# A change to a kernel

A Trainium2 kernel in Tile. Each change is traced through the code before it is run; then its result is given, and at the end why.

## The inputs

From the reference program:

~~~python
kernel_name = 'mk_perceiver_d2_seqx_r4_0c5ecc'
~~~

The reference program's inputs, by name, type and shape:

~~~text
x: float32 [16, 64, 256]
ctx_768: float32 [16, 1601, 192]
L0_xattn_wq: float32 [256, 256]
L0_xattn_bq: float32 [256]
L0_xattn_wk: float32 [192, 256]
L0_xattn_bk: float32 [256]
L0_xattn_wv: float32 [192, 256]
L0_xattn_bv: float32 [256]
L0_xattn_wo: float32 [256, 256]
L0_xattn_bo: float32 [256]
L0_attn_norm_w: float32 [256]
L0_attn_Wq: float32 [256, 1024]
L0_attn_Wkv: float32 [256, 1024]
L0_attn_Wout: float32 [512, 256]
L0_attn_q_gamma: float32 [16, 64]
L0_attn_k_gamma: float32 [8, 64]
L0_ffn_w1: float32 [256, 1024]
L0_ffn_b1: float32 [1024]
L0_ffn_w2: float32 [1024, 256]
L0_ffn_b2: float32 [256]
L1_xattn_Wq: float32 [256, 512]
L1_xattn_Wk: float32 [192, 512]
L1_xattn_Wv: float32 [192, 512]
L1_xattn_Wo: float32 [512, 256]
L1_xattn_bo: float32 [256]
L1_attn_t_k: float32 [256, 256]
L1_attn_t_v: float32 [256, 256]
L1_attn_t_q: float32 [256, 256]
L1_attn_W1: float32 [64, 256]
L1_attn_b1: float32 [64]
L1_attn_W2: float32 [256, 64]
L1_attn_b2: float32 [256]
L1_ffn_ln_gamma: float32 [256]
L1_ffn_ln_beta: float32 [256]
L1_ffn_router_w: float32 [8, 256]
L1_ffn_gate_up_w: float32 [8, 1536, 256]
L1_ffn_down_w: float32 [8, 256, 768]
L1_ffn_shared_gate_up_w: float32 [512, 256]
L1_ffn_shared_down_w: float32 [256, 256]
~~~

## The kernel

This version passes the check below. Parts that the changes do not touch are left out, as marked.

~~~python
import math
from contextlib import ExitStack
import concourse.bass as bass
import concourse.tile as tile
from concourse import mybir
from concourse._compat import with_exitstack
from concourse.bass_utils import run_bass_kernel_spmd
from concourse.masks import make_identity
F32 = mybir.dt.float32
I32 = mybir.dt.int32
BF16 = mybir.dt.bfloat16
AF = mybir.ActivationFunctionType
ALU = mybir.AluOpType
AX = mybir.AxisListType
PSUM = bass.MemoryType.PSUM
P = 128
B, N, D = 16, 64, 256
NT = B * N // P
S, DC = 1601, 192
# ... lines 20 to 22 left out
SP = NCH * P
# ... lines 24 to 27 left out
NE, FE, FS = 8, 768, 256
WE = 2 * 2 * FE + FE // P * D
CAP = B * N
SPARE = NE * CAP
BLOCKS = 15
XW = D + 2
# ... lines 34 to 40 stand in the diff
    -2.10102402082508e-06,
    -5.69250639462346e-05,
    -7.34990630326855e-04,
    -2.95459980854025e-03,
    -1.60960333262415e-02,
# ... lines 46 to 55 left out
class Perceiver:
    def __init__(self, tc, ctx, a, out):
        self.tc, self.nc, self.a, self.out = tc, tc.nc, a, out
        self.pool = ctx.enter_context(tc.tile_pool(name="resident", bufs=1))
        self.small = ctx.enter_context(tc.tile_pool(name="small", bufs=4))
        self.turn = 0
    def evacuate(self, out, in_):
        self.turn += 1
        if self.turn % 2:
            self.nc.vector.tensor_copy(out, in_)
        else:
            self.nc.scalar.copy(out, in_)
    def load(self, pool, shape, src, tag):
        t = pool.tile(shape, F32, tag=tag, name=tag)
        self.nc.sync.dma_start(t, src)
        return t
    def token_tiles(self):
        return [self.pool.tile([P, D], F32, tag=f"xn{t}", name=f"xn{t}") for t in range(NT)]
    def transposed_tiles(self):
        return [
            self.pool.tile([P, 2, 512], F32, tag=f"xt{h}", name=f"xt{h}") for h in range(2)
        ]
    def inverse_root(self, out, in_):
        self.nc.scalar.activation(in_, in_, AF.Sqrt)
        self.nc.vector.reciprocal(out, in_)
    def layernorm(self, src, out):
        nc = self.nc
        mv = self.small.tile([P, NT, 2], F32, tag="mv", name="mv", bufs=2)
        for t in range(NT):
            st = self.small.tile([P, 6], F32, tag="st", name="st")
            nc.vector.bn_stats(st, src[t])
            nc.vector.bn_aggr(mv[:, t, :], st)
        var = self.small.tile([P, NT], F32, tag="var", name="var", bufs=2)
        nc.vector.tensor_scalar(var, mv[:, :, 1], LN_EPS, None, ALU.add)
        rs = self.small.tile([P, NT], F32, tag="rs", name="rs", bufs=2)
        self.inverse_root(rs, var)
        for t in range(NT):
            nc.vector.tensor_scalar(
                out[t], src[t], mv[:, t, 0:1], rs[:, t : t + 1], ALU.subtract, ALU.mult
            )
    def transpose(self, psum, src, out, scale=None, bias=None):
        nc = self.nc
        for h in range(2):
            for c in range(2):
                ps = psum.tile([P, 512], F32, tag="tr", name="tr")
                for i in range(4):
                    nc.tensor.transpose(
                        ps[:, i * P : (i + 1) * P], src[4 * h + i][:, c * P : (c + 1) * P], self.ident
                    )
                to = out[h][:, c, :]
                if scale is not None and bias is not None:
                    nc.vector.tensor_scalar(
                        to, ps, scale[:, c : c + 1], bias[:, c : c + 1], ALU.mult, ALU.add
                    )
                elif scale is not None:
                    nc.vector.tensor_scalar(to, ps, scale[:, c : c + 1], None, ALU.mult)
                elif bias is not None:
                    nc.vector.tensor_scalar(to, ps, bias[:, c : c + 1], None, ALU.add)
                else:
                    self.evacuate(to, ps)
    def add_rows(self, row):
        for t in range(NT):
            self.nc.gpsimd.tensor_tensor(self.x[t], self.x[t], self.rows[:, row, :], ALU.add)
    def accumulate(self, ps, pairs):
        n = len(pairs)
        for i, (lhsT, rhs) in enumerate(pairs):
            self.nc.tensor.matmul(ps, lhsT, rhs, start=i == 0, stop=i == n - 1)
    def start(self):
        nc, a, pool = self.nc, self.a, self.pool
        self.x = []
        for t in range(NT):
            xt = pool.tile([P, D], F32, tag=f"x{t}", name=f"x{t}")
            nc.sync.dma_start(xt, a["x"][t * P : (t + 1) * P, :])
            self.x.append(xt)
        self.cols = self.load(pool, [P, C_END], a["cols"], "cols")
        self.ident = pool.tile([P, P], F32, tag="ident", name="ident")
        make_identity(nc, self.ident)
        self.rows = pool.tile([P, 3, D], F32, tag="rows", name="rows")
# ... lines 134 to 141 left out
        self.wo = self.load(pool, [P, 2, D], a["x0_wo"].rearrange("(k p) n -> p k n", p=P), "wd")
    def cross0(self):
        nc, tc, a = self.nc, self.tc, self.a
        units = 2 * B
        with ExitStack() as ctx:
            sb = ctx.enter_context(tc.tile_pool(name="c0", bufs=2))
            one = ctx.enter_context(tc.tile_pool(name="c0q", bufs=1))
            ps_s = ctx.enter_context(tc.tile_pool(name="c0s", bufs=1, space=PSUM))
# ... lines 150 to 153 left out
            mask = one.tile([P, 2], F32, tag="mask", name="mask")
# ... lines 155 to 177 left out
                    ps = ps_p.tile([P, 512], F32, tag="tr", name="kv")
# ... lines 179 to 203 left out
                made = [ps_p.tile([P, 512], F32, tag="tr", name="kv") for _ in parts]
# ... lines 205 to 227 left out
                made = [ps_p.tile([P, 4, P], F32, tag="tr", name="kv") for _ in groups]
# ... lines 229 to 255 left out
            def scores(u, pp, n, later):
                lo, hi = SCORES[n]
                s = ps_s.tile([P, 2, 512], F32, tag="s", name="s")
                for i in range(2):
                    r = slice(32 * (2 * pp + i), 32 * (2 * pp + i) + 32)
                    nc.tensor.matmul(
                        s[:, i, : hi - lo],
                        q[u % 2][r, u // 2, :],
                        kts[u % 3][r, lo:hi],
                        start=True,
                        stop=True,
                    )
                later()
                if n == 0:
                    mxs[u, pp] = self.small.tile([P, 2, 4], F32, tag="mx", name="mx")
                nc.vector.tensor_reduce(
                    mxs[u, pp][:, :, n : n + 1], s[:, :, : hi - lo], AX.X, ALU.max
                )
            def maxima(u, pp):
                nm = self.small.tile([P, 2], F32, tag="nm", name="nm")
                nc.vector.tensor_reduce(nm, mxs.pop((u, pp)), AX.X, ALU.max, negate=True)
                to = parts[pp][:, 2 * pp : 2 * pp + 2, :]
# ... lines 278 to 289 left out
            def weights_fill(u, pp, n):
                lo, hi = CHUNKS[n]
                w = ps_s.tile([P, 2, 4, P], F32, tag="w", name="w")
                rows = [slice(32 * j, 32 * j + 32) for j in (2 * pp, 2 * pp + 1)]
# ... lines 294 to 314 left out
            def weights_exp(u, pp, n, w):
                lo, hi = CHUNKS[n]
                if (u, n) not in pts:
                    pts[u, n] = sb.tile([P, 4, 4, P], F32, tag="pt", name="pt", bufs=3)
                nc.scalar.activation(
                    pts[u, n][:, 2 * pp : 2 * pp + 2, : hi - lo, :], w[:, :, : hi - lo, :], AF.Exp
                )
            def weigh(u, n):
                if n == 0:
                    os[u] = ps_s.tile([P, P], F32, tag="o", name="o")
                lo, hi = CHUNKS[n]
                pt, vt = pts.pop((u, n)), vts[u % 2]
                for k in range(lo, hi):
                    w = chunk_rows(k)
                    for e in range(2):
                        for j in range(4):
                            nc.tensor.matmul(
                                os[u][32 * j : 32 * j + 32, e * N : (e + 1) * N],
                                vt[:w, k, 2 * j + e, :],
                                pt[:w, j, k - lo, e * N : (e + 1) * N],
# ... lines 335 to 338 left out
                if n == 3:
                    sums[u] = sb.tile([P, P], F32, tag="os", name="os")
                    nc.scalar.copy(sums[u], os.pop(u))
            def finish(u):
                b, c = u // 2, u % 2
                ps = ps_s.tile([P, 4, 32], F32, tag="x", name="x")
                nc.tensor.transpose(ps.rearrange("p j d -> p (j d)"), sums.pop(u), self.ident)
                den = self.small.tile([P, 4], F32, tag="den", name="den")
                nc.vector.reciprocal(den, ps[:, :, 16])
                to = att[b // 2][N * (b % 2) : N * (b % 2) + N, c * P : (c + 1) * P]
                to = to.rearrange("p (j e d) -> p j e d", j=4, e=2)
                for e in range(2):
                    r = slice(N * e, N * e + N)
                    nc.vector.tensor_tensor(
                        to[:, :, e, :],
                        ps[r, :, :16],
# ... lines 355 to 360 stand in the diff
            with tc.manual_schedule():
                load(0)
                load(1)
                for t in range(-4, 8 * units + 13):
                    made = []
                    def fill(t=t, made=made):
                        if d := due(t, 10):
                            u, m = d
                            made.append((u, (m + 1) % 2, m // 2))
                            made.append(weights_fill(*made[0]))
                    if d := due(t, 0):
                        scores(d[0], d[1] % 2, d[1] // 2, fill)
                    else:
                        fill()
                    if made:
                        weights_exp(*made[0], made[1])
# ... lines 377 to 382 left out
                            maxima(d[0], pp)
                        if (d := due(t, 8 + pp)) and d[1] == 0:
                            maxima_by_row(d[0], pp)
                    if (d := due(t, 20)) and d[1] == 0:
# ... lines 387 to 401 stand in the diff
        self.skv = self.load(
# ... lines 403 to 598 stand in the diff
        self.yk = self.load(pool, [P, 4, D], a["x1_wkt"].rearrange("(k p) n -> p k n", p=P), "wb")
        self.yv = self.load(
            pool, [DH, 2, 512], a["x1_wv"].rearrange("(k p) n -> p k n", p=DH), "wc"
        )
        self.yo = self.load(pool, [P, 4, D], a["x1_wo"].rearrange("(k p) n -> p k n", p=P), "wd")
    def cross1(self, ps_m, scan, early):
        nc, tc, a = self.nc, self.tc, self.a
        units = 4 * B
        with ExitStack() as ctx:
            sb = ctx.enter_context(tc.tile_pool(name="c1", bufs=2))
            one = ctx.enter_context(tc.tile_pool(name="c1q", bufs=1))
            ps_s = ctx.enter_context(tc.tile_pool(name="c1s", bufs=2, space=PSUM))
            ps_w = ctx.enter_context(tc.tile_pool(name="c1w", bufs=2, space=PSUM))
# ... lines 612 to 621 stand in the diff
                rest = sb.tile([P, SA], F32, tag="ctr", name="ctr")
                nc.sync.dma_start(main, a["ctx_m"][b, :, :S])
                nc.sync.dma_start(rest, a["ctx_r"][b])
                cts[b] = main, rest
                full = (NCH - 1) * P
                nc.sync.dma_start(
                    cns[b % 2][:, : NCH - 1, :DC],
                    a["ctx"][b, :full, :].rearrange("(k p) d -> p k d", p=P),
                )
                nc.sync.dma_start(cns[b % 2][: S - full, NCH - 1, :DC], a["ctx"][b, full:, :])
            def queries(t):
                tok = slice((t % 4) * P, (t % 4 + 1) * P)
                m = ps_m.tile([P, 4, P], F32, tag="tr", name="m")
                for c in range(4):
                    self.accumulate(
                        m[:, c, :],
                        [
                            (self.yq[:, k, c * P : (c + 1) * P], xt[t // 4][:, k, tok])
# ... lines 640 to 642 left out
                qts[t] = sb.tile([P, 4, P], F32, tag="qt", name="qt")
                self.evacuate(qts[t], m)
            def queries_by_width(t, h):
                if h == 0:
                    qws[t] = sb.tile([P, 2, 2, 8, N], F32, tag="qw", name="qw")
                r = slice((h % 2) * 64, (h % 2) * 64 + 64)
                m = ps_m.tile([P, 2, P], F32, tag="tr", name="m")
                for i in range(2):
                    nc.tensor.matmul(
                        m[:, i, :],
                        self.yk[r, h // 2, i * P : (i + 1) * P],
                        qts[t][r, h // 2, :],
# ... lines 655 to 668 left out
            def scores_main(v):
                ss[v] = [ps_s.tile([P, 2, 512], F32, tag="s", name=f"s{n}") for n in range(2)]
# ... lines 671 to 678 left out
            def scores_rest(v):
                for n, (lo, hi) in enumerate(PARTS):
                    r = slice((n % 2) * 64, (n % 2) * 64 + 64)
                    at = 0 if n < 2 else 401
# ... lines 683 to 689 left out
            def weights(v):
                s0, s1 = ss.pop(v)
                mx = self.small.tile([P, 2], F32, tag="mx", name="mx")
# ... lines 693 to 702 left out
            def transposed(v, n):
                if n == 0:
                    pts[v] = sb.tile([P, NCH, P], F32, tag="pt", name="pt")
# ... lines 706 to 712 left out
                copy = nc.scalar.copy if n % 2 else nc.vector.tensor_copy
                copy(pts[v][:w, ks[0] : ks[-1] + 1, :], t[:w, : len(ks), :])
            def weigh(v):
                pt, cn = pts.pop(v), cns[v // 4 % 2]
# ... lines 717 to 724 left out
                den = self.small.tile([P, 1], F32, tag="den1", name="den1")
# ... lines 726 to 728 left out
            def sums_by_width(v):
                b, j = divmod(v, 4)
                if v % 8 == 0:
                    uts[b // 2] = sb.tile([DH, 2, 8, 2, N], F32, tag="ut", name="ut")
                m = ps_m.tile([DH, 2, P], F32, tag="tr", name="m")
                for i in range(2):
                    nc.tensor.transpose(m[:, i, :], us[v][:, i * DH : (i + 1) * DH], self.ident)
                for i in range(2):
                    self.evacuate(
                        uts[b // 2][:, i, 2 * j : 2 * j + 2, b % 2, :],
                        m[:, i, :].rearrange("p (e q) -> p e q", e=2),
                    )
            def values(t):
                m = ps_m.tile([P, 4, P], F32, tag="tr", name="m")
# ... lines 743 to 753 left out
                ats[t] = sb.tile([P, 4, P], F32, tag="at", name="at")
                self.evacuate(ats[t], m)
            def output(t):
                m = ps_m.tile([P, D], F32, tag="tr", name="m")
                self.accumulate(m, [(ats[t][:, k, :], self.yo[:, k, :]) for k in range(4)])
                nc.vector.tensor_tensor(self.x[t], m, self.x[t], ALU.add)
                scan.ready = t + 1
# ... lines 761 to 826 left out
        def psum(name):
            return ps_m.tile([P, 512], F32, tag="tr", name=name)
# ... lines 829 to 831 left out
            var = self.small.tile([P, 1], F32, tag="var1", name="var1")
            nc.vector.tensor_scalar(var, mv[:, 1:2], LN_EPS, None, ALU.add)
            xs = sb.tile([P, D], F32, tag="xs", name="xs")
# ... lines 835 to 978 left out
        xt = self.xt
        before = one.tile([P, P], F32, tag="before", name="before")
# ... lines 981 to 991 left out
        def psum(name):
            return ps_m.tile([P, 512], F32, tag="tr", name=name)
# ... lines 994 to 996 left out
            var = self.small.tile([P, 1], F32, tag="var1", name="var1")
# ... lines 998 to 1023 left out
            at = sb.tile([P, NE], F32, tag="at", name="at")
# ... lines 1025 to 1042 left out
    def moments(self, t):
        st = self.small.tile([P, 6], F32, tag="st", name="st")
        self.nc.vector.bn_stats(st, self.x[t])
        mv = self.small.tile([P, 2], F32, tag="mv1", name="mv1")
        self.nc.vector.bn_aggr(mv, st)
        return mv
    def normalized(self, to, t, mv, var):
        rs = self.small.tile([P, 1], F32, tag="rs1", name="rs1")
        self.inverse_root(rs, var)
        for xs in to:
            self.nc.vector.tensor_scalar(xs, self.x[t], mv[:, 0:1], rs, ALU.subtract, ALU.mult)
    def counted(self, pool, name, pattern, by, base=0):
        shape = [P] + [n for _, n in pattern]
        i = pool.tile(shape, I32, tag=f"{name}i", name=f"{name}i")
        self.nc.gpsimd.iota(i, pattern, base=base, channel_multiplier=by)
# ... lines 1058 to 1072 left out
        x, x2, p, q = (sb.tile([P, N], F32, tag=f"erf{n}", name=f"erf{n}")[r] for n in range(4))
# ... lines 1074 to 1101 left out
        def tile_of(name, shape, dtype=F32):
            return one.tile(shape, dtype, tag=name, name=name)
        shape = [P, NE, NE - 1]
        steps = self.counted(one, "steps", [[P, NE - 1]], 0, P)
        more = tile_of("more", shape)
# ... lines 1107 to 1120 left out
        shape = [P, BLOCKS, NE]
# ... lines 1122 to 1129 left out
        e, at = tile_of("blocke", [P, BLOCKS]), tile_of("blockat", [P, BLOCKS])
# ... lines 1131 to 1138 left out
        both = tile_of("blocks", [P, 2, BLOCKS], I32)
# ... lines 1140 to 1142 left out
    def experts(self, shared, rows, scan):
        nc, tc, xt, a = self.nc, self.tc, self.xt, self.a
        with ExitStack() as ctx:
            sb = ctx.enter_context(tc.tile_pool(name="mo", bufs=2))
            weights = ctx.enter_context(tc.tile_pool(name="wm", bufs=4))
            one = ctx.enter_context(tc.tile_pool(name="mo1", bufs=1))
# ... lines 1149 to 1157 left out
                hid = sb.tile([P, 2, 512], F32, tag="hids", name="hids")[:, :, :n]
# ... lines 1159 to 1182 left out
                xs[j] = sb.tile([P, XW], F32, tag="xs", name="xs", bufs=4)
                nc.sync.dma_start(xs[j], src)
            def turn(j):
                m = ps_m.tile([P, 512], F32, tag="tr", name="xst")
# ... lines 1187 to 1192 left out
            def hidden(j):
                gu = ws[j][:, : 4 * FE].rearrange("p (k n) -> p k n", k=2)
                hids[j] = sb.tile([P, 6, P], F32, tag="hid", name="hid")
                for i in range(3):
                    ps = ps_g.tile([P, 4, P], F32, tag="g", name="g")
                    for n in range(4):
                        lo = (n // 2) * FE + (2 * i + n % 2) * P
                        self.accumulate(
                            ps[:, n, :],
                            [(gu[:, k, lo : lo + P], xst[j][:, k, :]) for k in range(2)],
                        )
                    sg = sb.tile([P, 2, P], F32, tag="sg", name="sg")
                    nc.scalar.activation(sg, ps[:, :2, :], AF.Silu)
                    nc.vector.tensor_tensor(hids[j][:, 2 * i : 2 * i + 2, :], ps[:, 2:, :], sg, ALU.mult)
            def output(j):
                dn = ws[j][:, 4 * FE :].rearrange("p (k n) -> p k n", n=D)
                ps = ps_y.tile([P, D], F32, tag="y", name="y")
                self.accumulate(ps, [(hids[j][:, k, :], dn[:, k, :]) for k in range(6)])
                y = sb.tile([P, D], F32, tag="ys", name="ys")
                nc.vector.tensor_scalar(y, ps, xs[j][:, D + 1 :], None, ALU.mult)
                to = sb.tile([P, 1], I32, tag="to", name="to")
                nc.vector.tensor_copy(to, xs[j][:, D : D + 1])
                nc.gpsimd.indirect_dma_start(
                    self.out, bass.IndirectOffsetOnAxis(to, 0), y, None, compute_op=ALU.add
                )
            def load(j, table):
# ... lines 1219 to 1221 left out
                elif j < NE + BLOCKS:
                    n = j - NE
                    at = nc.sync.value_load(table[0:1, 0, n : n + 1], min_val=0, max_val=SPARE)
# ... lines 1225 to 1248 left out
    def gates(self, sb, logits, to):
# ... lines 1250 to 1263 left out
        less, den, gap, e2, g1 = (narrow(n) for n in ("less", "dene", "gap", "e2", "g1"))
# ... lines 1265 to 1267 left out
        nc.scalar.activation(probs, logits, AF.Exp, bias=less)
        top2, hot2 = largest(2, others)
        both = wide("both")
        nc.vector.tensor_tensor(both, hot1, hot2, ALU.add)
        nc.vector.tensor_reduce(den, probs, AX.X, ALU.add)
        nc.scalar.activation(gap, top2, AF.Exp, bias=less)
        nc.vector.reciprocal(den, den)
        nc.vector.scalar_tensor_tensor(gap, gap, -1.0, den, ALU.add, ALU.mult)
        nc.scalar.activation(e2, gap, AF.Exp)
        nc.vector.tensor_scalar(g1, e2, 1.0, None, ALU.add)
        nc.vector.reciprocal(to[0], g1)
        nc.vector.tensor_tensor(to[1], e2, to[0], ALU.mult)
        return (hot1, hot2), both
class Beside:
    def __init__(self, net, steps, inputs):
        self.net, self.ready = net, 0
        net.stepped = net.turned = 0
# ... lines 1285 to 1287 left out
    def go_on(self, long=False, behind=2):
        there = self.ready, self.net.stepped
# ... lines 1290 to 1304 left out
    def turn(self, tiles):
        while self.net.turned < tiles:
# ... lines 1307 to 1311 left out
def perceiver_kernel(ctx: ExitStack, tc: tile.TileContext, a: dict, out: bass.AP):
    net = Perceiver(tc, ctx, a, out)
    net.start()
    net.load_cross0()
    dram = ctx.enter_context(tc.tile_pool(name="rows", bufs=1, space=bass.MemoryType.DRAM))
    rows = dram.tile([SPARE + P, XW], F32, tag="rows", name="rows")
    with tc.tile_pool(name="w0", bufs=1) as weights:
# ... lines 1319 to 1326 stand in the diff
    net.load_steps(one)
# ... lines 1328 to 1334 stand in the diff
def layout(i):
    import numpy as np
    def columns(name):
        return i[name].reshape(-1, P).T
    def expert(gu, dn):
        parts = [
            w.transpose(0, 2, 1).reshape(len(w), -1, P, w.shape[1]).transpose(0, 2, 1, 3)
            for w in (gu, dn)
        ]
        return np.concatenate([w.reshape(len(w), P, -1) for w in parts], axis=2)
    cols = [
        columns(n)
        for n in (
            "L0_xattn_bq",
            "L0_xattn_bk",
            "L0_xattn_bv",
            "L0_attn_norm_w",
            "L0_ffn_b1",
            "L1_ffn_ln_gamma",
# ... lines 1354 to 1359 stand in the diff
        for m in range(2)
    ]
    arrays = {
        "x": i["x"].reshape(B * N, D),
        "ctx": i["ctx_768"],
        "ctx_m": ctx_t[:, :P, :SP],
        "ctx_h": np.concatenate([ctx_t[:, P:, :HALF], ctx_t[:, P:, HALF:]], axis=1),
        "ctx_r": np.concatenate(rest, axis=1),
        "cols": np.concatenate(cols, axis=1),
        "rows": np.concatenate([i["L0_xattn_bo"], i["L0_ffn_b2"], i["L1_xattn_bo"]]),
        "x0_wq": i["L0_xattn_wq"],
# ... lines 1371 to 1380 stand in the diff
        "x1_wkt": np.concatenate([i["L1_xattn_Wk"].T, i["L1_xattn_Wk"].T[:, P:]], axis=1),
        "x1_wv": i["L1_xattn_Wv"],
        "x1_wo": i["L1_xattn_Wo"],
        "t_kt": i["L1_attn_t_k"].T,
        "t_vt": i["L1_attn_t_v"].T,
# ... lines 1386 to 1388 left out
        "t_w2t": np.concatenate([i["L1_attn_W2"].T, i["L1_attn_b2"][None]]),
# ... lines 1390 to 1394 left out
    return {k: np.ascontiguousarray(v) for k, v in arrays.items()}
def kernel(**inputs):
    import concourse.bacc as bacc
    import numpy as np
    nc = bacc.Bacc("TRN2", target_bir_lowering=False, num_devices=1)
    arrays = layout({k: np.asarray(v) for k, v in inputs.items()})
    a = {
        k: nc.dram_tensor(f"in_{k}", v.shape, mybir.dt.from_np(v.dtype), kind="ExternalInput").ap()
# ... lines 1403 to 1408 left out
    return r.results[0]["out"][: B * N].reshape(B, N, D)
~~~

## The check

Each version is built for the chip and then run in the instruction-level simulator with its race detector on. The run must end, and the outputs must be finite and agree with the reference within bounds. A version can fail by a data race, a semaphore race, a deadlock, NaN or inf, wrong values, a read of memory that it has not written, or a refusal by the build. The simulator fills memory that was never written with NaN and refuses most reads of bytes that still belong to an earlier tile. Tile gives a tile its slot at its first write; tiles of one tag take their slots in the order in which the code first writes them, while other ready work may be reordered; a deadlock over slots is found when the kernel is built.

## Change 1, to the kernel above

~~~diff
--- before.py
+++ after.py
@@ -34,7 +34,7 @@
 LN_EPS = 1e-5
 RMS_EPS = 2.0**-23
 F32_MAX = 3.4028234663852886e38
-C_BQ, C_BK, C_BV, C_NORM, C_B1, C_GAMMA, C_BETA, C_END = 0, 2, 4, 6, 8, 16, 18, 20
+C_BQ, C_BK, C_BV, C_NORM, C_B1, C_GAMMA, C_BETA, C_GQ, C_GK, C_END = 0, 2, 4, 6, 8, 16, 18, 20, 28, 32
 ERF_P = [
     -2.72614225801306e-10,
     2.77068142495902e-08,
@@ -355,6 +355,19 @@
                         den[r, :].unsqueeze(2).to_broadcast([N, 4, 16]),
                         ALU.mult,
                     )
+            ats = {}
+            def sums_by_width(t):
+                ps = ps_p.tile([P, 2, P], F32, tag="tr", name="kv")
+                for c in range(2):
+                    nc.tensor.transpose(ps[:, c, :], att[t][:, c * P : (c + 1) * P], self.ident)
+                ats[t] = sb.tile([P, 2, P], F32, tag="at", name="at", bufs=1)
+                for c in range(2):
+                    bias = self.cols[:, C_BV + c : C_BV + c + 1]
+                    nc.vector.tensor_scalar(ats[t][:, c, :], ps[:, c, :], bias, None, ALU.add)
+            def output(t):
+                ps = ps_p.tile([P, D], F32, tag="tr", name="kv")
+                self.accumulate(ps, [(ats[t][:, k, :], self.wo[:, k, :]) for k in range(2)])
+                nc.vector.tensor_tensor(self.x[t], ps, self.x[t], ALU.add)
             def due(t, first, period=1):
                 u, m = divmod(t - first, 8)
                 return (u, m) if 0 <= u < units and m % period == 0 else None
@@ -387,15 +400,15 @@
                         finish(d[0])
                     if d := due(t, 13, 2):
                         weigh(d[0], d[1] // 2)
+                    n, m = divmod(t - 45, 32)
+                    if 0 <= n and m == 0:
+                        sums_by_width(n)
+                    if 0 <= n and m == 2:
+                        output(n)
                     if t % 16 == 4 and 20 <= t < 16 * B - 12:
                         load(t // 16 + 1)
-            at = self.transposed_tiles()
-            self.transpose(ps_p, att, at, bias=self.cols[:, C_BV : C_BV + 2])
-            for t in range(NT):
-                ps = ps_p.tile([P, D], F32, tag="tr", name="tr")
-                cols = slice((t % 4) * P, (t % 4 + 1) * P)
-                self.accumulate(ps, [(at[t // 4][:, k, cols], self.wo[:, k, :]) for k in range(2)])
-                nc.vector.tensor_tensor(self.x[t], ps, self.x[t], ALU.add)
+                sums_by_width(NT - 1)
+                output(NT - 1)
     def load_self(self, pool):
         nc, a = self.nc, self.a
         self.sq = self.load(pool, [P, 2, 1024], a["s_wq"].rearrange("(k p) n -> p k n", p=P), "sq")
@@ -403,196 +416,264 @@
             pool, [P, 2, 1024], a["s_wkv"].rearrange("(k p) n -> p k n", p=P), "skv"
         )
         self.so = self.load(pool, [P, 4, D], a["s_wo"].rearrange("(k p) n -> p k n", p=P), "so")
-        self.gam = pool.tile([P, 1536], F32, tag="gam", name="gam")
-        nc.gpsimd.dma_start(self.gam, a["gam"].partition_broadcast(P))
-        nc.vector.tensor_scalar(self.gam, self.gam, 1.0, 8.0, ALU.add, ALU.mult)
         self.f1 = self.load(pool, [P, 2, 1024], a["f_w1"].rearrange("(k p) n -> p k n", p=P), "f1")
         self.f2 = self.load(pool, [P, 8, D], a["f_w2"].rearrange("(k p) n -> p k n", p=P), "f2")
-    def self_attention(self):
+    def middle(self):
         nc, tc = self.nc, self.tc
+        H = 8
         with ExitStack() as ctx:
             sb = ctx.enter_context(tc.tile_pool(name="sa", bufs=2))
             one = ctx.enter_context(tc.tile_pool(name="sa1", bufs=1))
+            ps_q = ctx.enter_context(tc.tile_pool(name="saq", bufs=3, space=PSUM))
+            ps_m = ctx.enter_context(tc.tile_pool(name="sam", bufs=5, space=PSUM))
             mask = one.tile([P, N], F32, tag="mask", name="mask")
-            nc.gpsimd.memset(mask, 0.0)
-            stack = one.tile([P, N], F32, tag="stack", name="stack")
-            nc.vector.tensor_tensor(stack, self.ident[:, :N], self.ident[:, N:], ALU.add)
-            for g in range(2):
-                r = slice(g * N, g * N + N)
+            nc.gpsimd.memset(mask, 1.0)
+            for b in range(2):
+                r = slice(b * N, b * N + N)
                 nc.gpsimd.affine_select(
                     out=mask[r, :],
                     in_=mask[r, :],
-                    pattern=[[-1, N]],
+                    pattern=[[1, N]],
                     compare_op=ALU.is_ge,
-                    fill=-F32_MAX,
+                    fill=0.0,
                     base=0,
-                    channel_multiplier=1,
-                )
-            xn, xt = self.token_tiles(), self.transposed_tiles()
-            self.layernorm(self.x, xn)
-            ms = self.small.tile([P, NT], F32, tag="ms", name="ms", bufs=1)
-            for t in range(NT):
-                junk = sb.tile([P, D], F32, tag="junk", name="junk")
-                nc.scalar.activation(junk, xn[t], AF.Square, accum_out=ms[:, t : t + 1])
-            nc.vector.tensor_scalar(ms, ms, 1.0 / D, RMS_EPS, ALU.mult, ALU.add)
-            rr = self.small.tile([P, NT], F32, tag="rr", name="rr", bufs=1)
-            self.inverse_root(rr, ms)
-            for t in range(NT):
-                nc.vector.tensor_scalar(xn[t], xn[t], rr[:, t : t + 1], None, ALU.mult)
-            qk = [one.tile([P, 24, 64], F32, tag=f"qk{t}", name=f"qk{t}") for t in range(NT)]
-            v = [one.tile([P, 512], F32, tag=f"v{t}", name=f"v{t}") for t in range(NT)]
-            ssq = one.tile([P, NT, 24], F32, tag="ssq", name="ssq")
-            with tc.tile_pool(name="sap", bufs=4, space=PSUM) as ps_a, tc.tile_pool(
-                name="sat", bufs=2, space=PSUM
-            ) as ps_t:
-                self.transpose(ps_t, xn, xt, scale=self.cols[:, C_NORM : C_NORM + 2])
-                for t in range(NT):
-                    tok = slice((t % 4) * P, (t % 4 + 1) * P)
-                    flat = qk[t].rearrange("p h d -> p (h d)")
-                    for w, lo, to in (
-                        (self.sq, 0, flat[:, 0:512]),
-                        (self.sq, 512, flat[:, 512:1024]),
-                        (self.skv, 0, flat[:, 1024:1536]),
-                        (self.skv, 512, v[t]),
-                    ):
-                        ps = ps_a.tile([P, 512], F32, tag="a", name="a")
-                        self.accumulate(
-                            ps, [(xt[t // 4][:, k, tok], w[:, k, lo : lo + 512]) for k in range(2)]
-                        )
-                        self.evacuate(to, ps)
-                    sq = sb.tile([P, 24, 64], F32, tag="sqr", name="sqr")
-                    nc.gpsimd.tensor_tensor(sq, qk[t], qk[t], ALU.mult)
-                    nc.vector.tensor_reduce(ssq[:, t, :], sq, AX.X, ALU.add)
-            rn = one.tile([P, NT, 24], F32, tag="rn", name="rn")
-            nc.scalar.activation(ssq, ssq, AF.Sqrt)
-            nc.vector.tensor_scalar(ssq, ssq, 1e-12, None, ALU.max)
-            nc.vector.reciprocal(rn, ssq)
-            with tc.tile_pool(name="sb2", bufs=2, space=PSUM) as ps_t, tc.tile_pool(
-                name="sb1", bufs=1, space=PSUM
-            ) as ps_1:
-                def probabilities(t):
-                    nc.vector.tensor_tensor(
-                        qk[t], qk[t], rn[:, t, :].unsqueeze(2).to_broadcast([P, 24, 64]), ALU.mult
-                    )
-                    nc.gpsimd.tensor_tensor(
-                        qk[t], qk[t], self.gam.rearrange("p (h d) -> p h d", d=64), ALU.mult
-                    )
-                    qt = sb.tile([64, 8, 2, 2, N], F32, tag="qt", name="qt")
-                    kt = sb.tile([64, 8, 2, N], F32, tag="kt", name="kt")
-                    for hh in range(0, 8, 2):
-                        ps = ps_t.tile([64, 2, 2, 2, N], F32, tag="tr", name="tr")
-                        for h in range(2):
-                            for g in range(2):
-                                nc.tensor.transpose(
-                                    ps[:, h, :, g, :], qk[t][:, (hh + h) * 2 + g, :], self.ident
-                                )
-                        self.evacuate(
-                            qt[:, hh : hh + 2].rearrange("p h b g i -> p (h b g i)"),
-                            ps.rearrange("p h b g i -> p (h b g i)"),
-                        )
-                    for hh in range(0, 8, 4):
-                        ps = ps_t.tile([64, 4, P], F32, tag="tr", name="tr")
-                        for h in range(4):
-                            nc.tensor.transpose(ps[:, h, :], qk[t][:, 16 + hh + h, :], self.ident)
-                        self.evacuate(
-                            kt[:, hh : hh + 4].rearrange("p h b j -> p (h b j)"),
-                            ps.rearrange("p h q -> p (h q)"),
-                        )
-                    s = ps_1.tile([P, 16, N], F32, tag="s", name="s")
-                    for h in range(8):
+                    channel_multiplier=-1,
+                )
+            stack = one.tile([P, N], F32, tag="stack", name="stack")
+            nc.vector.tensor_tensor(stack, self.ident[:, :N], self.ident[:, N:], ALU.add)
+            gam, gk = (one.tile([P, n], F32, tag=f"gam{n}", name=f"gam{n}") for n in (8, 4))
+            nc.vector.tensor_scalar(gam, self.cols[:, C_GQ:C_GK], 1.0, 8.0, ALU.add, ALU.mult)
+            nc.vector.tensor_scalar(gk, self.cols[:, C_GK:C_END], 1.0, 8.0, ALU.add, ALU.mult)
+            by_pair = gam.rearrange("p (m g) -> p m g", g=2)
+            nc.vector.tensor_tensor(
+                by_pair, by_pair, gk.unsqueeze(2).to_broadcast([P, 4, 2]), ALU.mult
+            )
+            for w in (self.sq, self.skv):
+                for k in range(2):
+                    norm = self.cols[:, C_NORM + k : C_NORM + k + 1]
+                    nc.gpsimd.tensor_scalar(w[:, k, :], w[:, k, :], norm, None, ALU.mult)
+            vs = [one.tile([P, H, 65], F32, tag=f"v{i}", name=f"v{i}") for i in range(2)]
+            for t in vs:
+                nc.gpsimd.memset(t[:, :, 64:], 1.0)
+            def psum(name):
+                return ps_m.tile([P, 512], F32, tag="m", name=name)
+            def norm(t, n, scale, bias):
+                mv = self.moments(t)
+                var = self.small.tile([P, 1], F32, tag="var1", name="var1")
+                nc.vector.tensor_scalar(var, mv[:, 1:2], scale, bias, ALU.mult, ALU.add)
+                xs = sb.tile([P, D], F32, tag=f"xs{n}", name=f"xs{n}")
+                self.normalized([xs], t, mv, var)
+                return xs
+            def by_width(xs, to, copy):
+                m = psum("t")
+                for c in range(2):
+                    nc.tensor.transpose(
+                        m[:, c * P : (c + 1) * P], xs[:, c * P : (c + 1) * P], self.ident
+                    )
+                copy(to, m[:, : 2 * P].rearrange("p (c n) -> p c n", c=2))
+            def add_row(t, row):
+                nc.gpsimd.tensor_tensor(self.x[t], self.x[t], self.rows[:, row, :], ALU.add)
+            x1, x2, x3, xts, xt2s, made, ssqs, qks, qts, kts, ps, os, ats, hids, ys = (
+                {} for _ in range(15)
+            )
+            def norm1(t):
+                x1[t] = norm(t, 1, 1.0 + RMS_EPS, RMS_EPS * LN_EPS)
+            def turn1(t):
+                xts[t] = sb.tile([P, 2, P], F32, tag="xt1", name="xt1")
+                by_width(x1.pop(t), xts[t], nc.scalar.copy)
+            def project(t, n):
+                w, lo = (self.sq, 512 * n) if n < 2 else (self.skv, 512 * (n - 2))
+                m = (ps_m if n == 3 else ps_q).tile(
+                    [P, 512], F32, tag="m" if n == 3 else "q", name="a"
+                )
+                self.accumulate(m, [(xts[t][:, k, :], w[:, k, lo : lo + 512]) for k in range(2)])
+                if n == 3:
+                    nc.scalar.copy(vs[t % 2][:, :, :64], m.rearrange("p (h d) -> p h d", d=64))
+                    return
+                made[t, n] = m
+                sq = sb.tile([P, 8, 64], F32, tag="sqr", name="sqr")
+                nc.scalar.activation(sq, m.rearrange("p (h d) -> p h d", d=64), AF.Square)
+                if t not in ssqs:
+                    ssqs[t] = self.small.tile([P, 24], F32, tag="ssq", name="ssq", bufs=2)
+                nc.vector.tensor_reduce(ssqs[t][:, 8 * n : 8 * n + 8], sq, AX.X, ALU.add)
+            def inverse_norms(t):
+                nc.scalar.activation(ssqs[t], ssqs[t], AF.Sqrt)
+                nc.vector.tensor_scalar(ssqs[t], ssqs[t], 1e-12, None, ALU.max)
+                nc.vector.reciprocal(ssqs[t], ssqs[t])
+                qks[t] = sb.tile([P, 3, 8, 64], F32, tag="qk", name="qk")
+            def over_norm(t, n):
+                nc.vector.tensor_tensor(
+                    qks[t][:, n],
+                    made.pop((t, n)).rearrange("p (h d) -> p h d", d=64),
+                    ssqs[t][:, 8 * n : 8 * n + 8].unsqueeze(2).to_broadcast([P, 8, 64]),
+                    ALU.mult,
+                )
+            def turn_keys(t):
+                m = psum("t")
+                for i in range(4):
+                    nc.tensor.transpose(
+                        m[:, i * P : (i + 1) * P], qks[t][:, 2, 2 * i : 2 * i + 2, :], self.ident
+                    )
+                kts[t] = sb.tile([P, 4, P], F32, tag="kt", name="kt")
+                nc.scalar.copy(kts[t], m.rearrange("p (m n) -> p m n", m=4))
+            def turn_queries(t, n):
+                if n == 0:
+                    qts[t] = sb.tile([P, 8, P], F32, tag="qt", name="qt")
+                m = psum("t")
+                for i in range(4):
+                    nc.tensor.transpose(
+                        m[:, i * P : (i + 1) * P], qks[t][:, n, 2 * i : 2 * i + 2, :], self.ident
+                    )
+                nc.vector.tensor_tensor(
+                    qts[t][:, 4 * n : 4 * n + 4, :],
+                    m.rearrange("p (m n) -> p m n", m=4),
+                    gam[:, 4 * n : 4 * n + 4].unsqueeze(2).to_broadcast([P, 4, P]),
+                    ALU.mult,
+                )
+            def scores(t):
+                ss = [psum(f"s{e}").rearrange("p (m n) -> p m n", m=4) for e in range(2)]
+                q, k = qts.pop(t), kts.pop(t)
+                for m in range(4):
+                    for e in range(2):
+                        r = slice(e * 64, e * 64 + 64)
                         for b in range(2):
+                            c = slice(b * N, b * N + N)
                             nc.tensor.matmul(
-                                s[:, 2 * h + b, :],
-                                qt[:, h, b].rearrange("p g i -> p (g i)"),
-                                kt[:, h, b],
+                                ss[e][c, m, :].rearrange("p (g i) -> p g i", g=2),
+                                k[r, m, c],
+                                q[r, 2 * m : 2 * m + 2, c],
                                 start=True,
                                 stop=True,
                             )
-                    p = sb.tile([P, 16, N], F32, tag="p", name="p")
-                    nc.scalar.activation(p, s, AF.Tanh, scale=1.0 / 50.0)
-                    nc.vector.scalar_tensor_tensor(
-                        p,
-                        p,
-                        50.0 / 8.0,
-                        mask.unsqueeze(1).to_broadcast([P, 16, N]),
-                        ALU.mult,
-                        ALU.add,
-                    )
-                    mx = self.small.tile([P, 16], F32, tag="mx16", name="mx16")
-                    nc.vector.tensor_reduce(mx, p, AX.X, ALU.max)
+                p = ps[t] = sb.tile([P, 2, 4, 2 * N], F32, tag="p", name="p")
+                for e in range(2):
+                    nc.scalar.activation(p[:, e], ss[e], AF.Tanh, scale=1.0 / 50.0)
+                    nc.scalar.activation(p[:, e], p[:, e], AF.Exp, scale=50.0 / 8.0)
+                    of = p[:, e].rearrange("p m (g i) -> p (m g) i", g=2)
                     nc.gpsimd.tensor_tensor(
-                        p, p, mx.unsqueeze(2).to_broadcast([P, 16, N]), ALU.subtract
-                    )
-                    nc.scalar.activation(p, p, AF.Exp)
-                    return p
-                def attend(t, p):
-                    den = self.small.tile([P, 16], F32, tag="den16", name="den16")
-                    nc.vector.tensor_reduce(den, p, AX.X, ALU.add)
-                    nc.vector.reciprocal(den, den)
-                    nc.gpsimd.tensor_tensor(
-                        p, p, den.unsqueeze(2).to_broadcast([P, 16, N]), ALU.mult
-                    )
-                    ps = ps_t.tile([P, 8, N], F32, tag="tr", name="tr")
-                    for h in range(8):
+                        of, of, mask.unsqueeze(1).to_broadcast([P, 8, N]), ALU.mult
+                    )
+            def attend(t):
+                made = [psum(f"o{i}") for i in range(3)]
+                p, v = ps.pop(t), vs[t % 2]
+                for i in range(H + 1):
+                    for b, h in ((0, i), (1, i - 1)):
+                        if not 0 <= h < H:
+                            continue
+                        r = slice(b * N, b * N + N)
+                        ps_o, at = (made[b], h) if h < H - 1 else (made[2], b)
                         nc.tensor.matmul(
-                            ps[:, h, :],
-                            p[:, 2 * h : 2 * h + 2, :].rearrange("p b j -> p (b j)"),
+                            ps_o[:, at * 65 : (at + 1) * 65],
+                            p[r, h % 2, h // 2, :],
+                            v[r, h, :],
+                            start=True,
+                            stop=True,
+                        )
+                o = os[t] = sb.tile([P, 2, H, 64], F32, tag="o", name="o")
+                for m, to in zip(made, (o[:, 0, : H - 1, :], o[:, 1, : H - 1, :], o[:, :, H - 1, :])):
+                    n = to.shape[1]
+                    m = m[:, : n * 65].rearrange("p (h d) -> p h d", d=65)
+                    den = self.small.tile([P, n], F32, tag=f"den{n}", name="den")
+                    nc.vector.reciprocal(den, m[:, :, 64])
+                    nc.vector.tensor_tensor(
+                        to, m[:, :, :64], den.unsqueeze(2).to_broadcast([P, n, 64]), ALU.mult
+                    )
+            def join(t):
+                m = psum("j").rearrange("p (m b n) -> p m b n", m=4, b=2)
+                o = os.pop(t)
+                for i in range(4):
+                    for b in range(2):
+                        nc.tensor.matmul(
+                            m[:, i, b, :],
+                            o[:, b, 2 * i : 2 * i + 2, :].rearrange("p h d -> p (h d)"),
                             stack,
                             start=True,
                             stop=True,
                         )
-                    pt = sb.tile([P, 8, N], F32, tag="pt", name="pt")
-                    self.evacuate(pt, ps)
-                    at = sb.tile([P, 4, P], F32, tag="at", name="at")
-                    for b in range(2):
-                        rows = slice(b * N, b * N + N)
-                        o = ps_1.tile([P, 4, N], F32, tag=f"o{b}", name=f"o{b}")
-                        for h in range(8):
-                            nc.tensor.matmul(
-                                o[(h % 2) * 64 : (h % 2) * 64 + 64, h // 2, :],
-                                v[t][rows, h * 64 : (h + 1) * 64],
-                                pt[rows, h, :],
-                                start=True,
-                                stop=True,
-                            )
-                        self.evacuate(at[:, :, rows], o)
-                    ps = ps_1.tile([P, D], F32, tag="y", name="y")
-                    self.accumulate(ps, [(at[:, k, :], self.so[:, k, :]) for k in range(4)])
-                    nc.vector.tensor_tensor(self.x[t], ps, self.x[t], ALU.add)
-                pending = None
-                for t in range(NT):
-                    p = probabilities(t)
-                    if pending is not None:
-                        attend(*pending)
-                    pending = (t, p)
-                attend(*pending)
-    def feed_forward(self):
-        nc, tc = self.nc, self.tc
-        with tc.tile_pool(name="ff", bufs=2) as sb, tc.tile_pool(
-            name="ffp", bufs=2, space=PSUM
-        ) as ps_2, tc.tile_pool(name="ffh", bufs=3, space=PSUM) as ps_h:
-            xn, xt = self.token_tiles(), self.transposed_tiles()
-            self.layernorm(self.x, xn)
-            self.add_rows(1)
-            self.transpose(ps_2, xn, xt)
-            for h in range(2):
-                hid = sb.tile([P, 8, 512], F32, tag="hid", name="hid")
-                for f in range(8):
-                    ps = ps_h.tile([P, 512], F32, tag="h", name="h")
+                ats[t] = sb.tile([P, 4, P], F32, tag="at", name="at")
+                nc.scalar.copy(ats[t], m.rearrange("p m b n -> p m (b n)"))
+            def attention_out(t):
+                m = psum("y")[:, :D]
+                at = ats.pop(t)
+                self.accumulate(m, [(at[:, k, :], self.so[:, k, :]) for k in range(4)])
+                nc.vector.tensor_tensor(self.x[t], m, self.x[t], ALU.add)
+            def norm2(t):
+                x2[t] = norm(t, 2, 1.0, LN_EPS)
+                add_row(t, 1)
+            def turn2(t):
+                xt2s[t] = sb.tile([P, 2, P], F32, tag="xt2", name="xt2")
+                by_width(x2.pop(t), xt2s[t], nc.scalar.copy)
+            def hidden(t, n):
+                if n == 0:
+                    hids[t] = sb.tile([P, 8, P], F32, tag="hid", name="hid")
+                m = psum("h").rearrange("p (f n) -> p f n", f=4)
+                for i in range(4):
+                    f = 4 * n + i
                     self.accumulate(
-                        ps, [(self.f1[:, k, f * P : (f + 1) * P], xt[h][:, k, :]) for k in range(2)]
-                    )
+                        m[:, i, :],
+                        [(self.f1[:, k, f * P : (f + 1) * P], xt2s[t][:, k, :]) for k in range(2)],
+                    )
+                for i in range(4):
+                    f = 4 * n + i
                     nc.scalar.activation(
-                        hid[:, f, :], ps, AF.Gelu, bias=self.cols[:, C_B1 + f : C_B1 + f + 1]
-                    )
-                for i in range(4):
-                    t = 4 * h + i
-                    ps = ps_2.tile([P, D], F32, tag="y", name="y")
-                    self.accumulate(
-                        ps,
-                        [(hid[:, f, i * P : (i + 1) * P], self.f2[:, f, :]) for f in range(8)],
-                    )
-                    nc.vector.tensor_tensor(self.x[t], ps, self.x[t], ALU.add)
+                        hids[t][:, f, :],
+                        m[:, i, :],
+                        AF.Gelu,
+                        bias=self.cols[:, C_B1 + f : C_B1 + f + 1],
+                    )
+            def feed_out(t, n):
+                if n == 0:
+                    ys[t] = psum("y")[:, :D]
+                for f in range(4 * n, 4 * n + 4):
+                    nc.tensor.matmul(
+                        ys[t], hids[t][:, f, :], self.f2[:, f, :], start=f == 0, stop=f == 7
+                    )
+                if n == 1:
+                    nc.vector.tensor_tensor(self.x[t], ys.pop(t), self.x[t], ALU.add)
+            def norm3(t):
+                x3[t] = norm(t, 3, 1.0, LN_EPS)
+                add_row(t, 2)
+            def turn3(t):
+                tok = slice(t % 4 * P, (t % 4 + 1) * P)
+                by_width(x3.pop(t), self.xt[t // 4][:, :, tok], nc.vector.tensor_copy)
+            def each(*pieces):
+                for f, t, *more in pieces:
+                    if 0 <= t < NT:
+                        f(t, *more)
+            with tc.manual_schedule():
+                for t in range(-1, NT + 2):
+                    before, after = t - 1, t + 1
+                    each(
+                        (turn_keys, t),
+                        (turn_queries, t, 0),
+                        (turn2, before),
+                        (turn_queries, t, 1),
+                    )
+                    if t < 0:
+                        norm1(after)
+                    each(
+                        (hidden, before, 0),
+                        (hidden, before, 1),
+                        (turn1, after),
+                        (scores, t),
+                        (turn3, before - 1),
+                        (feed_out, before, 0),
+                        (project, after, 2),
+                        (attend, t),
+                        (project, after, 0),
+                        (join, t),
+                        (project, after, 1),
+                        (inverse_norms, after),
+                        (over_norm, after, 2),
+                        (over_norm, after, 0),
+                        (attention_out, t),
+                        (over_norm, after, 1),
+                        (norm2, t),
+                        (project, after, 3),
+                        (feed_out, before, 1),
+                        (norm3, before),
+                        (norm1, after + 1),
+                    )
     def load_cross1(self):
         a, pool = self.a, self.pool
         self.yq = self.load(pool, [P, 2, 512], a["x1_wq"].rearrange("(k p) n -> p k n", p=P), "wa")
@@ -612,10 +693,7 @@
             cns = [one.tile([P, NCH, DC + 1], F32, tag=f"cn{i}", name=f"cn{i}") for i in range(2)]
             for t in cns:
                 nc.gpsimd.memset(t[:, :, DC:], 1.0)
-            xn, xt = self.token_tiles(), self.xt
-            self.layernorm(self.x, xn)
-            self.add_rows(2)
-            self.transpose(ps_m, xn, xt)
+            xt = self.xt
             cts, qts, qws, ss, ps, pts, us, uss, uts, ats = ({} for _ in range(10))
             def load(b):
                 main = sb.tile([P, S], F32, tag="ctm", name="ctm")
@@ -1319,8 +1397,8 @@
         net.load_self(weights)
         net.cross0()
         net.load_cross1()
-        net.self_attention()
-        net.feed_forward()
+        net.xt = net.transposed_tiles()
+        net.middle()
     one = ctx.enter_context(tc.tile_pool(name="st1", bufs=1))
     sb = ctx.enter_context(tc.tile_pool(name="st", bufs=2))
     ps_m = ctx.enter_context(tc.tile_pool(name="tr", bufs=2, space=PSUM))
@@ -1328,7 +1406,6 @@
     router = net.load(one, [P, 2, 8], a["m_rw"].rearrange("(k p) n -> p k n", p=P), "rw")
     net.ps_m = ps_m
     shared = net.load(one, [P, 6 * FS], a["m_sw"], "sw")
-    net.xt = net.transposed_tiles()
     scan = Beside(net, net.steps(one, sb, ps_m), net.inputs(one, sb, ps_m, router, rows))
     net.cross1(ps_m, scan, lambda: net.mark_rows(one, rows))
     net.experts(shared, rows, scan)
@@ -1354,6 +1431,8 @@
             "L1_ffn_ln_beta",
         )
     ]
+    cols.append(i["L0_attn_q_gamma"].reshape(4, 2, 2, 64).transpose(1, 3, 0, 2).reshape(P, 8))
+    cols.append(i["L0_attn_k_gamma"].reshape(4, 2, 64).transpose(1, 2, 0).reshape(P, 4))
     ctx_t = np.pad(i["ctx_768"].transpose(0, 2, 1), ((0, 0), (0, 0), (0, 2 * HALF - S)))
     rest = [
         np.concatenate([ctx_t[:, P:, slice(*PARTS[n])] for n in (m, m + 2)], axis=2)
@@ -1371,10 +1450,9 @@
         "x0_wk": np.concatenate([i["L0_xattn_wk"], i["L0_xattn_wk"][P:]]),
         "x0_wv": np.concatenate([i["L0_xattn_wv"], i["L0_xattn_wv"][P:]]),
         "x0_wo": i["L0_xattn_wo"],
-        "s_wq": i["L0_attn_Wq"],
+        "s_wq": i["L0_attn_Wq"].reshape(D, 4, 2, 2, 64).transpose(0, 1, 3, 2, 4).reshape(D, 1024),
         "s_wkv": i["L0_attn_Wkv"],
         "s_wo": i["L0_attn_Wout"],
-        "gam": np.concatenate([i["L0_attn_q_gamma"].ravel(), i["L0_attn_k_gamma"].ravel()]),
         "f_w1": i["L0_ffn_w1"],
         "f_w2": i["L0_ffn_w2"],
         "x1_wq": i["L1_xattn_Wq"],
~~~

### Trace

1. Hunks in order.
 - Constants: `C_GQ=20`, `C_GK=28`, `C_END` 20→32.
 - `cross0`: new `sums_by_width(t)` and `output(t)`, using the `ps_p` tag "tr" and a new SBUF tag "at" with `bufs=1`. They are called inside the loop and once after it; the old tail is removed.
 - `load_self`: `gam` is dropped.
 - `self_attention` and `feed_forward` become `middle`, with PSUM pools of 3 and 5 banks, SBUF tags xs1..3, xt1, xt2, sqr, qk, kt, qt, p, o, at, hid, and persistent `vs`.
 - `cross1`: `xt = self.xt`; its norm and transpose are removed.
 - Main: `net.xt` is set before `middle`.
 - `layout`: two gamma blocks join `cols`, `s_wq` is permuted, `gam` is gone.

2. Is `cols` 32 wide? The old lists give 2+2+2+2+8+2+2=20. `reshape(P, 8)` adds 20..27 and `reshape(P, 4)` adds 28..31. This matches `C_GQ:C_GK` and `C_GK:C_END`.

3. Does `cross0` read `att[t]` before it is complete? `finish(d[0])` runs at step 20+8u. Tile n needs units 4n..4n+3, the last at 44+32n, and `sums_by_width(n)` fires at 45+32n. First: 44, 45, output at 47. Middle, n=3: 140, 141, 143. The loop ends at 8*32+12=268, where `finish(31)` runs. Step 269 for n=7 is outside, and the two calls after the loop cover `NT - 1`. For n=6 the steps are 237 and 239. No tile is lost or doubled.

4. Can "at" with one slot block? `output(n)` reads it two steps later and the next first write is 32 steps on, so its release precedes that write in code order. The "tr" PSUM tiles are filled and evacuated within one function. Bias column `C_BV + c` matches feature block c, as before. The growth of 1 KiB is set against the 6 KiB `gam` removed.

5. `middle` trips run t=-1..9. At t=-1: `norm1(0)`, `turn1(0)`, projections 2, 0, 1, then norms, projection 3, `norm1(1)`. At t=0: keys and queries of 0, `turn1(1)`, `scores(0)`, `attend(0)`, `join(0)`, `attention_out(0)`, `norm2(0)`, `norm1(2)`. At t=4: `turn2(3)`, `hidden(3)`, `turn3(2)`, `feed_out(3)`, `norm3(3)`. At t=8: `turn2(7)` through `norm3(7)`. At t=9: `turn3(before - 1)` is `turn3(7)`. Each dictionary entry is made before it is read.

6. PSUM sums to 3+5=8 banks, with the `cross0` pools closed and the later `ps_m` not yet open. Tag "q": projections 2, 0, 1 hold three tiles until the three `over_norm` calls, all in the same trip, so three slots suffice.

7. Tag "m", five slots: can PE wait on itself? `ys[t]` stays open from `feed_out(.,0)` to `feed_out(.,1)`. Between them `attend` takes three (four live), then `join`, `attention_out` and projection 3 take one each. A strict rotation would return to the `ys` slot at `attention_out`, which would be a cycle. Slots, however, come from a free pool at first write, and the three `attend` tiles are evacuated earlier in code order by the vector lines in `attend`. The most needed at once is five or fewer, so no cycle follows.

8. Row tiles sharing a bank. In `scores`, e selects rows 0 or 64 and also the bank `ss[e]`, while b selects column halves; each bank sees one row tile. In `attend`, b selects rows and `made[b]`, but head 7 of both goes to `made[2]`. Sequence: i=7 issues (0,7) into `made[2]` from rows 0, then (1,6) into `made[1]` from rows 64; i=8 issues (1,7) into `made[2]` from rows 64. Can (0,7) and (1,7) overlap? The Trainium skill's PSUM page warns that different row tiles must not write one bank at the same time. Its TensorE page states that matmuls start and complete in program order. (1,7) shares its row tile with (1,6), so it streams after (1,6), which started after the equally long (0,7). The stagger separates the two writes; a small doubt stays over the pipeline's tail and how the detector models it.

9. Query permutation: columns become (m,g,e,d). Projection n holds blocks m=2n, 2n+1, and each `2 * i : 2 * i + 2` is e=0,1 of pair 4n+i=2m+g. After transposition partition is e*64+d. Gamma from (m,e,g,d) transposed (1,3,0,2) gives row (e,d), column 2m+g. Keys give row (e,d), column m. `q[r, 2 * m : 2 * m + 2, c]` and `k[r, m, c]` agree.

10. Mask: scores are now keys on partitions, queries free. Pattern +1 with multiplier -1 keeps i-j>=0, the old condition transposed. Multiplying by 0 after Exp replaces the old -F32_MAX. Without a maximum the exponent is at most 6.25, and the diagonal survives, so no denominator is zero.

11. Values: column 64 of `vs` is set to 1.0, so each 65-wide product carries its sum. 7*65=455 columns fit 512. `join` multiplies by `stack`, adding the two g halves after division, which is linear and equal to the old order. `at` rows (h%2,d), column h//2, match `so`.

12. Norm: the old product is (x-mean)/sqrt(var+RMS_EPS*(var+LN_EPS)); the new scale `1.0 + RMS_EPS` and bias `RMS_EPS * LN_EPS` give the same. The norm weight moves into both weight tensors by row, matching `C_NORM + k`. `add_row` follows the norm, as before.

13. Operands: GpSimd touches only SBUF (mask, p, weights, x, `vs`, `rows` and `cols`). Vector lines have one PSUM input each. PSUM writes come from PE in fp32. A transpose input of shape [P,2,64] is contiguous with 128 columns; whether the builder demands two dims is not printed.

14. `self.xt`: `turn3` writes both halves over tiles 0..7 before `cross1` reads them. The old users of tags xt0/xt1 end in `cross0`, and the first write waits for that release. SBUF shrinks: eight `qk` tiles of 6 KiB and eight `v` of 2 KiB go; the new pool is about 70 KiB.

15. No certain fault is found. The riskiest access is the pair of row tiles in `made[2]`, closed by the (1,6) matmul between them; next come the slot held by `ys` and the 3-D transpose inputs. The forecast is a pass.

Verdict before the run: it passes the check (chance of passing: 77 in 100).

### Result

The version failed with a data race.

~~~text
PsumBankConflict: PSUM bank conflict (core 0): PE WRITE(o2_10359) and the earlier PE WRITE(o2_10359) both use PSUM bank 6, partitions 0-31, and nothing orders them: the earlier instruction is PE instruction #7888 and engine PE is only synchronized with PE instructions through #7872. PSUM collision: two Tensor Engine matmuls from different row tiles (stationary operands at SBUF partitions 0 and 64, tiling mode 64x128) write the same PSUM bank quadrant (partitions 0-127 and 0-127) without ordering. The PE array runs different row tiles of one tiling mode concurrently; on trn2 this is NRT error 1004 (PSUM_COLLISION) at 4 or more fp32 columns per matmul and silently wrong sums at 1-2 columns.
Prior Instruction I-10373 :  PE Matmult out=[dt.float32@o2_10359_set:[[512, 128], [1, 65]]] in=[dt.float32@v0_10237_set+455:[[520, 64], [1, 65]], dt.float32@p_10343_set+896:[[1024, 64], [1, 128]]] start_tensor_calc=True stop_tensor_calc=True tile_size=(64, 128) tile_position=(0, 0) 
Current Instruction I-10375 :  PE Matmult out=[dt.float32@o2_10359_set+65:[[512, 128], [1, 65]]] in=[dt.float32@v0_10237_set+33735:[[520, 64], [1, 65]], dt.float32@p_10343_set+66432:[[1024, 64], [1, 128]]] start_tensor_calc=True stop_tensor_calc=True tile_size=(64, 128) tile_position=(64, 0)  update:S[PE_49]++1
~~~

## Trying a fix

Step 8 found this pair and wrongly cleared it: `o2_10359` is `made[2]`, I-10373 and I-10375 are head 7's two matmuls, from partitions 0 and 64. PE's synchronization through #7872 leaves #7888 unordered. Here each row tile gets its own bank; tag "m" has room.

~~~diff
--- before.py
+++ after.py
@@ -555,5 +555,5 @@
                     )
             def attend(t):
-                made = [psum(f"o{i}") for i in range(3)]
+                made = [psum(f"o{i}") for i in range(4)]
                 p, v = ps.pop(t), vs[t % 2]
                 for i in range(H + 1):
@@ -562,5 +562,5 @@
                             continue
                         r = slice(b * N, b * N + N)
-                        ps_o, at = (made[b], h) if h < H - 1 else (made[2], b)
+                        ps_o, at = (made[b], h) if h < H - 1 else (made[2 + b], 0)
                         nc.tensor.matmul(
                             ps_o[:, at * 65 : (at + 1) * 65],
@@ -571,5 +571,6 @@
                         )
                 o = os[t] = sb.tile([P, 2, H, 64], F32, tag="o", name="o")
-                for m, to in zip(made, (o[:, 0, : H - 1, :], o[:, 1, : H - 1, :], o[:, :, H - 1, :])):
+                parts = [o[:, b, s, :] for s in (slice(0, H - 1), slice(H - 1, H)) for b in range(2)]
+                for m, to in zip(made, parts):
                     n = to.shape[1]
                     m = m[:, : n * 65].rearrange("p (h d) -> p h d", d=65)
~~~

Each of the four banks in `attend` now receives one row tile, and `scores` already separates its row tiles by `ss[e]`. The new risk is slots: open `ys` plus four tiles fill all five of tag "m". Earlier tiles are evacuated first in code order, and the four are read before `join` writes, so no cycle should arise. The one-column `den1` fits its tag. Faults after the first `attend` could still be hidden. Chance of passing: 85 in 100.

The patched version passed the check.

The run confirms that four banks cure the fault: both head-7 products remain, in different tiles, and the staggered order of heads is kept. With `ys` open, `attend` now fills all five "m" slots, so it gives up the spare one, and it adds a fourth reciprocal and multiply. The build found no slot deadlock, and the values agreed. The patched version was not run on a chip. No other printed place shares a bank this way.

## Why change 1 failed

The Trainium skill's PSUM page has the rule that decides this: two row tiles may not write one bank at the same time, and software must order them. Disjoint columns do not help.

Before the change, the old `attend` gave each batch a tile of its own, `tag=f"o{b}"`, so all matmuls into one bank started at the same SBUF partition. Gathering the eighth head of both batches into one tile removed that.

A chip is exposed too: the page measured error 1004 for such writes into one bank and 32-partition quadrant at four or more columns, and these have 65 and cover all four quadrants. Whether this spacing collides on silicon is not run.

The trace in hindsight. Step 8 closed the pair wrongly: "The stagger separates the two writes". It took start and completion in program order, with one matmul between, to keep two writes apart. The TensorE page promises no such separation: matmuls of different row groups run concurrently, about 4 ns apart in start, while finishing in order. The PSUM page asks for synchronization, and the printed loop has none; that sufficed before the run. Step 15 repeats the error where it calls the pair "closed by the (1,6) matmul between them".

Step 7's conclusion held: as first changed, `ys`, the tiles of `attend`, `join`, `attention_out` and projection 3 make seven "m" tiles over five slots, and the build found no deadlock, as the run reached the race check. The patched version has eight such tiles with at most five open, and passed as well.

Step 14's "about 70 KiB" sums right: 66 KiB in the two-slot tags of `sb` and under 5 KiB in `one`. Step 3's count holds. The patched version's outputs agree with the reference, which bears out the mask, gamma and width arithmetic of steps 9 to 12, and its build took the transpose inputs that step 13 left open.

To carry over. When matmuls that contract over different partition groups, and so run on different row tiles, are packed into one PSUM tile, check that no two row tiles of one tiling mode write the same quadrant of a bank unless a wait or an explicit drain orders them; issue order, even with a matmul of the same tiling mode between them, does not.
